# A change to a kernel

A Trainium2 kernel in raw Bass. Each change is traced through the code before it is run; then its result is given, and at the end why.

## The inputs

The reference program's inputs, by name, type and shape:

~~~text
x: float32 [4, 512, 512]
fside_BxSxS_0: float32 [4, 512, 512]
cond_512: float32 [4, 128]
L0_cond_w: float32 [512]
L0_cond_u: float32 [512]
L0_attn_Wq: float32 [512, 512]
L0_attn_Wk: float32 [512, 512]
L0_attn_Wv: float32 [512, 512]
L0_attn_Wg: float32 [512, 512]
L0_attn_Wo: float32 [512, 512]
L0_attn_gamma: float32 [512]
L0_attn_beta: float32 [512]
L0_cond2_w: float32 [512]
L0_cond2_u: float32 [512]
L0_ffn_gate_weight: float32 [16, 512]
L0_ffn_e_score_correction_bias: float32 [16]
L0_ffn_gate_proj: float32 [16, 352, 512]
L0_ffn_up_proj: float32 [16, 352, 512]
L0_ffn_down_proj: float32 [16, 512, 352]
L0_ffn_shared_gate_w: float32 [704, 512]
L0_ffn_shared_up_w: float32 [704, 512]
L0_ffn_shared_down_w: float32 [512, 704]
L1_cond_w: float32 [512]
L1_cond_u: float32 [512]
L1_attn_W_in: float32 [2192, 512]
L1_attn_W_theta: float32 [32, 512]
L1_attn_W_lambda: float32 [16, 512]
L1_attn_W_out: float32 [512, 1024]
L1_attn_B_bias: float32 [1, 64]
L1_attn_C_bias: float32 [1, 64]
L1_attn_A_log: float32 [16]
L1_attn_D_param: float32 [16]
L1_attn_dt_bias: float32 [16]
L1_cond2_w: float32 [512]
L1_cond2_u: float32 [512]
L1_ffn_gate_w: float32 [2048, 512]
L1_ffn_up_w: float32 [2048, 512]
L1_ffn_down_w: float32 [512, 2048]
~~~

## The kernel

This version passes the check below. Parts that the changes do not touch are left out, as marked.

~~~python
from contextlib import ExitStack
import concourse.bass as bass
from concourse import mybir
import numpy as np
F32 = mybir.dt.float32
F32R = mybir.dt.float32r
BF16 = mybir.dt.bfloat16
U32 = mybir.dt.uint32
ALU = mybir.AluOpType
ACT = mybir.ActivationFunctionType
AX = mybir.AxisListType
P = 128
NB, T, D = 4, 512, 512
NC = D // P
NT = T // P
# ... lines 16 to 23 left out
TOPK = 6
SLOTS, HALF = 256, 128
NWH = NB * T * TOPK // SLOTS
NHF = (NB * T * TOPK + NE * (HALF - 1)) // HALF - 2 * NWH
NTL = NWH + NHF
# ... lines 29 to 32 left out
SH, SP_, SN = 16, 64, 64
# ... lines 34 to 42 left out
    def __init__(self, sem, per, unit=1, before=0):
        self.sem, self.per, self.unit, self.before = sem, per, unit, before
    def at(self, b, k):
        return (b * self.per + k + self.before) * self.unit
# ... lines 47 to 59 left out
        row, at, size = np.arange(P), np.arange(P // 2), 1 << i
# ... lines 61 to 85 left out
    at, n = {}, 0
    for k, v in parts.items():
        at[k] = (n, v.shape[1])
# ... lines 89 to 101 left out
def build(nc, A, out, scratch_fq, scratch_mx):
# ... lines 103 to 113 left out
    with ctx:
# ... lines 115 to 118 left out
        def series(name, steps, once=False):
            sem = ctx.enter_context(nc.semaphore(name))
            return [Event(sem, 0 if once else steps, 1, i) for i in range(steps)]
        banks = [ctx.enter_context(nc.psum_tensor(f"bank{i}", [P, 512], F32)) for i in range(8)]
        def bank(i, rows=P):
            return banks[i][0:rows, :]
        passed = ctx.enter_context(nc.semaphore("passed"))
        def hold(eng):
            eng.sem_inc(passed, 1)
        const = sb("const", ctab.shape[1])
        def cst(name, rows=P):
            a, n = cat[name]
            return const[0:rows, a:a + n]
        eps_ln, eps_rms, one = (const[:, cat["eps"][0] + i:cat["eps"][0] + i + 1] for i in range(3))
        xT = sb("xT", NC * T)
        hT = sb("hT", NC * T)
# ... lines 135 to 157 left out
        csl = carve(NT * SH)
        eL = carve(NT * SH)
        ecs = carve(NT * SH)
        dend = carve(NT * SH)
        ncs = carve(NT * SH)
# ... lines 163 to 169 left out
        NTK = NT * TOPK
        at0 = pos[0] - NB * NT - 8 - 2 * NB * NTK - NC - 4 - 5 * NT * SH
        sel_slot = small[:, at0:at0 + NB * NTK]
        sel_e = small[:, at0 + 96:at0 + 96 + NB * NTK]
        base = small[:, at0 + 192:at0 + 192 + NE]
        slot_u = [small[:, at0 + 208 + i * NTK:at0 + 208 + (i + 1) * NTK].bitcast(U) for i in range(2)]
# ... lines 176 to 178 left out
        def w(a, n, parts=P):
            assert a + n <= WCOLS, (a, n)
            return work[0:parts, a:a + n]
        RCOLS = 12288
        parts = sb("parts", RCOLS)
        big = parts[:, :]
# ... lines 185 to 191 left out
        setup_pe, wo_beta = series("setup_pe", 2, once=True)
        setup_act, wo_scaled = series("setup_act", 2, once=True)
# ... lines 194 to 196 left out
        r_half, r_scan, r_done = series("r_dve", 3)
        r_ek, r_eu, r_eu2 = series("r_act", 3)
# ... lines 199 to 204 left out
        x2_ready = ev("x2_ready", NT)
        sig2 = ev("sig2", NT)
        h2_ready = ev("h2_ready", NT)
# ... lines 208 to 238 left out
        ln_mean, ln_var, m_logit, m_pref = series("row_pe", 4)
        ln_sd, m_score = series("row_act", 2)
        *h1_ready, m_mask, m_slot = series("row_dve", NC + 2)
# ... lines 242 to 253 left out
        ids_put = [ev(f"ids_put{i}", NTK, 16) for i in range(2)]
        relaid = ev("relaid", 0, 16)
        e_tab, e_phys, *e_pad = series("e_tab", 5, once=True)
# ... lines 257 to 269 left out
        e_y = ev("e_y", 2)
# ... lines 271 to 273 left out
        y_acc = ev("y_acc", NB * NTK)
        y_sum = ev("y_sum", NT)
        y_tr = ev("y_tr", NT)
        ld_xb = ev("ld_xb", 1, 16)
        ld_r2 = ev("ld_r2", 1, 16)
        ld_r3 = ev("ld_r3", 1, 16)
        ld_sm = ev("ld_sm", 1, 16)
        ld_sw = ev("ld_sw", 4, 16)
# ... lines 282 to 288 stand in the diff
        s_xg = ev("s_xg", NT)
        s_csb = ev("s_csb", NT * 4)
        s_exp = ev("s_exp", NT * 4)
        s_free = ev("s_free", NT)
        s_m = ev("s_m", NT * 4)
        s_yd = ev("s_yd", NT)
# ... lines 295 to 322 left out
        def ch(ap, c):
            return ap[:, c * T:(c + 1) * T]
        def r3(ap, n):
            return ap.rearrange("p (a n) -> p a n", n=n)
        def tile_of(x, k):
            return x[:, 0:NC * T].rearrange("p (c t) -> p c t", c=NC)[:, :, k * P:(k + 1) * P]
# ... lines 329 to 331 left out
        tot, at = [], 0
# ... lines 333 to 337 left out
        Am = [w(6144, 2048), big[:, 0:2048]]
# ... lines 339 to 351 left out
        shw = [big[:, 2048 + j * (GUW + DW):2048 + (j + 1) * (GUW + DW)] for j in range(ST)]
# ... lines 353 to 357 left out
        fch = [big[:, 11264 + s * T:11264 + (s + 1) * T] for s in range(2)]
        LEVEL_PIECES = [{i: 6 + 4 * c + n for n, i in enumerate((0, 1, 4, 5))} for c in range(NC - 1)] + [{3: 18, 4: 19}]
# ... lines 360 to 377 left out
        hg = [r3(big[:, a:a + 2 * D], D) for a in (768, 9408)]
        yo = [w(14848 + s * 1024, 1024) for s in range(2)]
        xt = [r3(xT[:, s * 1024:(s + 1) * 1024], SLOTS) for s in range(2)]
        einter = [hT[:, s * 768:(s + 1) * 768] for s in range(2)]
        esg = big[:, 0:768]
# ... lines 383 to 386 left out
        pin = [big[:, PQ + s * 512:PQ + (s + 1) * 512] for s in range(NIN)]
        pq = [big[:, PQ + 2048 + s * 512:PQ + 2560 + s * 512] for s in range(2)]
        pt_ = [big[:, PQ + 3072 + s * 512:PQ + 3584 + s * 512] for s in range(2)]
        pv = [big[:, PQ + 4096 + s * 512:PQ + 4608 + s * 512] for s in range(NQV)]
        pm = [big[:, PQ + 5632 + s * 512:PQ + 6144 + s * 512] for s in range(NQV)]
        pamx = [big[:, PQ + 7168 + s * 64:PQ + 7232 + s * 64] for s in range(NQV)]
        NFQ, NMX = 26, 48
        NPREP = NFQ + NMX
# ... lines 395 to 401 stand in the diff
        wm6 = w(14912, 1024).rearrange("p (c o) -> p c o", c=NC)
        ynT = w(0, 8 * T)
        ynT8 = ynT.rearrange("p (i t) -> p i t", i=8)
        xh = [w(4096 + k * 1024, 1024) for k in range(NT)]
        o = 8192
        Xd = w(o, 1024)
# ... lines 408 to 411 left out
        state = w(o + 4096, 1024, SN)
        tm = w(13312, NT * 3 * SH).rearrange("p (k a h) -> p k a h", k=NT, a=3)
        Btm = w(13504, NT * SN).rearrange("p (k n) -> p k n", k=NT)
        Gm = w(13760, NT * P).rearrange("p (k n) -> p k n", k=NT)
        Dx = w(16320, 1024)
        BCn = small2[0:SN, 0:2 * T].rearrange("p (a t) -> p a t", a=2)
# ... lines 418 to 423 left out
        bsq = w(o, 2 * T, SN).rearrange("p (a t) -> p a t", a=2)
        brs = w(14912, 2 * T, SN).rearrange("p (a t) -> p a t", a=2)
        th = w(o + 1024, T, SN)
        ang = w(o + 1536, T, SN)
        trg = w(o + 2048, 2 * T, SN).rearrange("p (a t) -> p a t", a=2)
        nrd = w(o + 3072, 2 * T, SN).rearrange("p (a t) -> p a t", a=2)
# ... lines 430 to 435 left out
        fw = [big[:, s * 6144:(s + 1) * 6144].rearrange("p (m c o) -> p m c o", m=3, c=4) for s in range(2)]
# ... lines 437 to 450 left out
        LAST = NTL - 3
# ... lines 452 to 463 left out
        def _(sp):
            for dst, src in ((const[:, :], A["consts"]), (condT, A["condT"]),
                             (wu, A["wu"]), (gwT, A["gwT"]),
                             (gate_bias, A["gate_bias"].rearrange("(a n) -> a n", a=1).to_broadcast([P, NE])),
                             (bcb, A["bc_bias"]), (alog, A["A_log"].rearrange("(a n) -> a n", n=1)),
                             (dtb, A["dt_bias"].rearrange("(a n) -> a n", n=1)),
                             (Dbc, A["D_param"].rearrange("(a n) -> a n", a=1).to_broadcast([P, SH]))):
# ... lines 471 to 504 left out
            def store_r(m):
                b, _, c = unit_of(m)
                sp.wait_ge(r_done.sem, r_done.at(m, 1))
                for g in range(2):
                    sp.dma_start(d_r[b, g][:, c, :], ch(R[g], c)).then_inc(st_r[m % 2].sem, 16)
# ... lines 510 to 542 left out
            def first_tiles():
                sp.wait_ge(e_tab.sem, e_tab.at(0, 1))
                for i in range(2):
                    sp.wait_ge(ids_put[i].sem, ids_put[i].at(1, NTK))
# ... lines 547 to 575 left out
            def load_batch(b):
                sp.dma_start(r3(xb[:, :], T), d_x[b]).then_inc(ld_xb.sem, 16)
# ... lines 578 to 585 left out
            for j in range(NTL):
# ... lines 587 to 603 left out
                if j == NTL - 2:
# ... lines 605 to 610 left out
                    for m in (2, 3, 1):
                        sp.dma_start(wzx[:, m, :, :], scratch_fq[m]).then_inc(ld_sw.sem, 16)
                for jj in ([j - 1] if j else []) + ([j] if j == NTL - 1 else []):
                    sp.wait_ge(e_y.sem, e_y.at(jj, 2))
# ... lines 615 to 617 left out
            sp.dma_start(wm6, scratch_fq[6][:, :, 0:256]).then_inc(ld_sm.sem, 16)
            for b in range(NB):
                for m in (2, 0, 1, 3) if b else (0,):
# ... lines 621 to 624 left out
                    sp.dma_start(wzx[:, m, :, :], scratch_fq[m]).then_inc(ld_sw.sem, 16)
                if b == 0:
                    sp.wait_ge(y_sum.sem, y_sum.at(0, NT))
                for m in range(2):
                    sp.dma_start(wout[:, m, :, :], scratch_fq[4 + m]).then_inc(ld_so.sem, 16)
                if b:
                    load_r3(b)
                    sp.wait_ge(x4_ready.sem, x4_ready.at(b - 1, NC))
                    sp.dma_start(out[b - 1], r3(X2[(b - 1) % 2][:, :], T)).then_inc(stored.sem, 16)
                for ib in range(FB):
                    s = ib % 2
                    if ib == 0:
                        sp.wait_ge(s_xz.sem, s_xz.at(b, NT * 4))
# ... lines 638 to 642 left out
                    if ib == 1 and b + 1 < NB:
                        load_batch(b + 1)
                        sp.dma_start(wm6, scratch_fq[6][:, :, 0:256]).then_inc(ld_sm.sem, 16)
            for oc in range(NC):
                sp.wait_ge(x4_ready.sem, x4_ready.at(NB - 1, oc + 1))
                sp.dma_start(out[NB - 1][:, oc, :], ch(X2[(NB - 1) % 2], oc)).then_inc(stored.sem, 16)
            sp.wait_ge(stored.sem, 16 * (NB - 1 + NC))
        @block.tensor
        def _(pe):
            pe.wait_ge(ld_const.sem, 16 * 9)
            idn = cst("ident")
            pe.matmul(bank(0)[:, 0:NB], cst("ones"), condT, start=True, stop=True).then_inc(setup_pe.sem, 1)
# ... lines 655 to 764 left out
            def attention_out(b):
                pe.wait_ge(y_evac.sem, y_evac.at(b * NC + NC - 1, 1))
                pe.matmul(bank(0), cst("avg_d"), ch(yT, NC - 1), start=False, stop=True).then_inc(ln_mean.sem, 1)
# ... lines 768 to 781 left out
            def route_and_share(b):
# ... lines 783 to 805 left out
                for j in range(ST):
# ... lines 807 to 814 left out
                    if j == (0 if b == NB - 1 else 1):
                        pe.wait_ge(m_mask.sem, m_mask.at(b, 1))
                        pe.matmul(bank(7)[:, 64:128], cst("tri"), rk[:, 448:512], start=True, stop=True)
                        pe.matmul(bank(7)[:, 128:192], cst("ones"), rk[:, 448:512], start=True, stop=True)\
# ... lines 819 to 822 left out
            for b in range(NB):
# ... lines 824 to 828 left out
                for k in range(NC):
                    if k == NC - 1:
                        pe.wait_ge(h0_ready.sem, h0_ready.at(b, 2))
                    for m in PIECES[:2]:
                        mm = pe.matmul(bank(PB0[m]), gw[:, m, k, :], ch(hT, k), start=(k == 0), stop=(k == NC - 1))
# ... lines 834 to 845 left out
            def expert_x(j):
# ... lines 847 to 849 left out
                for s in subs(j):
                    if j:
                        pe.wait_ge(e_xt.sem, e_xt.at(j - 1, s + 1))
                    for c in range(NC):
                        mm = pe.transpose(bank(XB[s])[:, c * P:(c + 1) * P], hg[j % 2][:, s, c * P:(c + 1) * P], idn)
# ... lines 855 to 865 left out
            def half_turn(j):
                pe.wait_ge(e_int.sem, j + 1)
                for m in range(EC):
                    n = min(P, EI - m * P)
                    mm = pe.transpose(bank(XB[1])[0:n, m * P:(m + 1) * P], erow(j)[:, m * P:m * P + n], idn)
                mm.then_inc(e_row.sem, 1)
            def expert_down(j):
# ... lines 873 to 877 left out
                for s in subs(j):
                    if j:
                        pe.wait_ge(e_y.sem, e_y.at(j - 1, s + 1))
# ... lines 881 to 886 left out
            def prep_transpose(i):
# ... lines 888 to 890 left out
                for c in range(4):
                    mm = pe.transpose(bank(QB_)[:, c * P:(c + 1) * P], pq[i % 2][:, c * P:(c + 1) * P], idn)
# ... lines 893 to 896 left out
            for j in range(NTL):
# ... lines 898 to 919 left out
                if j + 1 < NTL:
# ... lines 921 to 924 left out
                    expert_down(j - 1)
                for i in prep_tiles(j - 1)[1:]:
                    prep_transpose(i)
            expert_down(NTL - 1)
            def combine(b, k):
                pe.wait_ge(y_sum.sem, y_sum.at(b, k + 1))
# ... lines 931 to 958 stand in the diff
                            mm = pe.matmul(bank(3 + q, SN), cst("avg_n", SN), bsq[:, q, :], start=True, stop=True)
# ... lines 960 to 972 stand in the diff
                            tk = slice(kk * P, (kk + 1) * P)
                            for a, src in enumerate((gmt, bet, cst_)):
                                pe.transpose(bank(2)[:, (kk * 3 + a) * SH:(kk * 3 + a + 1) * SH], src[:, tk],
                                             idn[0:SH, 0:SH])
                            pe.transpose(bank(3)[:, kk * SN:(kk + 1) * SN], BCn[:, 0, tk], idn[0:SN, 0:SN])
                        pe.matmul(bank(4)[:, 0:NT * SH], cst("ones", SH), dl, start=True, stop=True)\
                          .then_inc(s_tm.sem, 1)
                        for kk in range(NT):
                            tk = slice(kk * P, (kk + 1) * P)
                            mm = pe.matmul(bank(5)[:, tk], BCn[:, 0, tk], BCn[:, 1, tk], start=True, stop=True)
                        mm.then_inc(s_cb.sem, 1)
                    if i >= 2:
                        pe.wait_ge(s_silu.sem, s_silu.at(b, i - 1))
                    for kk in range(NC):
                        mm = pe.matmul(bank(6 + i % 2), ch(hT, kk)[:, k * P:(k + 1) * P], wzx[:, m, kk, :],
                                       start=(kk == 0), stop=(kk == NC - 1))
# ... lines 989 to 994 stand in the diff
                        pe.wait_ge(x3_ready.sem, x3_ready.at(b, NT))
                    if t == 3:
                        pe.wait_ge(f_vx.sem, f_vx.at(b, t))
                    for c in range(NC):
                        mm = pe.transpose(bank(dst)[:, c * P:(c + 1) * P], ch(hT, c)[:, t * P:(t + 1) * P], idn)
                    mm.then_inc(f_tx.sem, 1)
                def xq_transpose(t):
# ... lines 1002 to 1006 left out
                    for c in range(NC):
                        mm = pe.transpose(bank(6)[:, c * P:(c + 1) * P], fqx[t % 2][:, c * P:(c + 1) * P], idn)
# ... lines 1009 to 1021 left out
                def y_transposes(k):
                    pe.wait_ge(s_yn.sem, s_yn.at(b, k + 1))
                    for i in range(8):
                        mm = pe.transpose(bank(2 + i // 4)[:, (i % 4) * P:(i % 4 + 1) * P],
                                          Yt[k % 2][:, i * P:(i + 1) * P], idn)
                    mm.then_inc(s_tr.sem, 1)
                def out_project(k, half):
# ... lines 1029 to 1034 left out
                    for oc in range(2 * half, 2 * half + 2):
                        for i in range(8):
                            mm = pe.matmul(bank(7)[:, oc * P:(oc + 1) * P], wout[:, i // 4, i % 4, oc * P:(oc + 1) * P],
                                           ynT8[:, i, k * P:(k + 1) * P], start=(i == 0), stop=(i == 7))
                    if half:
                        mm.then_inc(s_out.sem, 1)
                for k in range(NT):
# ... lines 1042 to 1044 left out
                    for h in range(2):
                        col = slice(h * 512, (h + 1) * 512)
                        mm = pe.matmul(bank(h), cst("shift"), xh[k][:, col], start=True, stop=(k == 0))
                        if k:
                            mm = pe.matmul(bank(h), cst("edge"), xh[k - 1][:, col], start=False, stop=True)
# ... lines 1050 to 1067 left out
                    else:
                        pe.wait_ge(s_tmc.sem, s_tmc.at(b, 1))
                    for h in range(2):
                        mm = pe.matmul(bank(2 + h), BCn[:, 1, t], state[:, h * 512:(h + 1) * 512],
# ... lines 1072 to 1079 left out
                    if k < NT - 1:
                        pe.wait_ge(s_xdec.sem, s_xdec.at(b, k + 1))
                        for h in range(2):
                            mm = pe.matmul(bank(4 + h, SN), Btm[:, k, :], Xd[:, h * 512:(h + 1) * 512],
# ... lines 1084 to 1092 left out
                def f_transposes(i):
# ... lines 1094 to 1098 left out
                    for c in range(4):
                        mm = pe.transpose(bank(6)[:, c * P:(c + 1) * P], fq[i % 2][:, c * P:(c + 1) * P], idn)
# ... lines 1101 to 1159 left out
        def _(act):
# ... lines 1161 to 1167 left out
            def sigmoids0(b):
# ... lines 1169 to 1171 left out
                for c in range(NC):
                    act.activation(ch(hT, c), ch(X1[b % 2], c), ACT.Sigmoid).then_inc(sig0.sem, 1)
# ... lines 1174 to 1218 left out
            def y_out(u):
                act.wait_ge(g_y.sem, g_y.at(u, 1))
                act.activation(ch(yT, u % NC), bank(6), ACT.Copy).then_inc(y_evac.sem, 1)
            for b in range(NB):
# ... lines 1223 to 1255 left out
                for c in range(NC):
                    act.wait_ge(ln_cent.sem, ln_cent.at(b, c + 1))
                    act.activation(ch(ysq, c), ch(yT, c), ACT.Square).then_inc(ln_sq.sem, 1)
# ... lines 1259 to 1262 left out
                for c in range(NC):
                    act.wait_ge(x1a.sem, x1a.at(b, c + 1))
                    act.activation(ch(H1[b], c), ch(X1[b % 2], c), ACT.Sigmoid).then_inc(sig1.sem, 1)
# ... lines 1266 to 1274 left out
                for j in range(ST):
# ... lines 1276 to 1278 left out
                    act.activation(sgt[j % 2], bank(4), ACT.Silu).then_inc(m_silu.sem, 1)
# ... lines 1280 to 1299 left out
            def expert_y(j):
                for s in subs(j):
# ... lines 1302 to 1306 left out
                    act.activation(yo[j % 2][:, s * D:(s + 1) * D], bank(s), ACT.Copy)\
                       .then_inc(e_y.sem, 2 // len(subs(j)))
# ... lines 1309 to 1314 left out
            for j in range(NTL):
# ... lines 1316 to 1318 left out
                if half_tile(j):
                    act.activation(esg[:, 0:EI], bank(4)[:, 0:EI], ACT.Silu).then_inc(e_silu.sem, 2)
                else:
                    act.activation(esg[:, 0:2 * SLOTS], bank(4), ACT.Silu).then_inc(e_silu.sem, 1)
# ... lines 1323 to 1326 left out
                if not half_tile(j):
                    act.wait_ge(e_up.sem, e_up.at(j, 1))
                    act.activation(esg[:, 2 * SLOTS:3 * SLOTS], bank(5)[:, 0:SLOTS], ACT.Silu).then_inc(e_silu.sem, 1)
                for i in prep_tiles(j):
                    scale_groups(i)
                if j + 1 < NTL:
# ... lines 1333 to 1337 left out
                    prep_out(i)
                if j:
                    expert_y(j - 1)
                for i in prep_tiles(j - 1)[1:]:
                    prep_out(i)
            expert_y(NTL - 1)
# ... lines 1344 to 1351 stand in the diff
                for i in range(2):
                    q = act.activation(bsq[:, i, :], bank(i, SN), ACT.Square)
                q.then_inc(s_sq.sem, 1)
                act.activation(th, bank(2, SN), ACT.Copy)
                act.activation(lamt, bank(2)[96:96 + SH, :], ACT.Sigmoid).then_inc(s_th.sem, 1)
                act.wait_ge(s_v.sem, s_v.at(b, 1))
# ... lines 1358 to 1386 stand in the diff
                        h = k * SH + g * 4 + hh
                        q = act.activation(Md[g][:, hh * P:(hh + 1) * P], bank(CB[g])[:, hh * P:(hh + 1) * P],
                                           ACT.Exp, bias=ncs[:, h:h + 1])
                    q.then_inc(s_exp.sem, 1)
                def normalise(k):
                    act.wait_ge(s_yr.sem, s_yr.at(b, k + 1))
                    act.activation(Yt[k % 2], Yt[k % 2], ACT.Copy, scale=ss[:, 2:3]).then_inc(s_yn.sem, 1)
                def sigmoid3(k):
                    act.wait_ge(x3_ready.sem, x3_ready.at(b, k + 1))
                    act.activation(tile_of(hT, k), tile_of(X2[b % 2], k), ACT.Sigmoid).then_inc(sig3.sem, 1)
                def y_evacuate(k):
                    act.wait_ge(s_tr.sem, s_tr.at(b, k + 1))
                    for i in range(2):
                        q = act.activation(ynT8[:, 4 * i:4 * i + 4, k * P:(k + 1) * P], r3(bank(2 + i), P), ACT.Copy)
# ... lines 1401 to 1421 left out
                for i in range(FB * NT + 1):
# ... lines 1423 to 1427 left out
                    if i < FB * NT:
# ... lines 1429 to 1431 left out
                        act.activation(fs[i % 2], bank(4), ACT.Silu).then_inc(f_silu.sem, 1)
# ... lines 1433 to 1442 left out
        def _(pool):
# ... lines 1444 to 1448 left out
            for b in range(NB):
# ... lines 1450 to 1466 left out
                for i in range(NTK):
                    tk = b * NT + i // TOPK
# ... lines 1469 to 1472 left out
            for j in range(NTL):
# ... lines 1474 to 1482 left out
            def collect(b):
                for n in range(NTK):
                    k = b * NTK + n
                    if b:
                        pool.wait_ge(y_acc.sem, k - NYG + 1)
                    pool.indirect_dma_start(yg[k % NYG] if b else yg0[k], None, d_y,
# ... lines 1489 to 1491 left out
            pool.wait_ge(st_y[0].sem, 16 * ((NTL + 1) // 2))
            pool.wait_ge(st_y[1].sem, 16 * (NTL // 2))
            collect(0)
            for b in range(NB):
                def per_head(dst, src, factor):
                    rows = dst.shape[0]
                    f3 = factor.unsqueeze(2).to_broadcast([rows, SH, SP_])
                    return pool.tensor_tensor(r3(dst, SP_), r3(src, SP_), f3, ALU.mult)
                pool.wait_ge(s_tmc.sem, s_tmc.at(b, 1))
                pool.wait_ge(s_silu.sem, s_silu.at(b, NT * 4))
                per_head(Xg[0], xh[0], tm[:, 0, 0, :]).then_inc(s_gx.sem, 1)
                for k in range(NT):
# ... lines 1504 to 1506 left out
                    per_head(Dx, xh[k], Dbc).then_inc(s_dx.sem, 1)
                    if k < NT - 1:
                        pool.wait_ge(s_xg.sem, s_xg.at(b, k + 1))
                        per_head(Xd, Xg[k % 2], dend[:, hs]).then_inc(s_xdec.sem, 1)
                        per_head(Xg[(k + 1) % 2], xh[k + 1], tm[:, k + 1, 0, :]).then_inc(s_gx.sem, 1)
                        pool.wait_ge(s_yo.sem, s_yo.at(b, k + 1))
                        per_head(state, state, eL[0:SN, hs]).then_inc(s_sdec.sem, 1)
# ... lines 1514 to 1517 left out
        def _(dve):
            tt, ts, stt = dve.tensor_tensor, dve.tensor_scalar, dve.scalar_tensor_tensor
# ... lines 1520 to 1638 left out
            def attention(b):
# ... lines 1640 to 1697 left out
                for c in range(NC):
                    tt(ch(yT, c), ch(yT, c), bank(0), ALU.subtract).then_inc(ln_cent.sem, 1)
# ... lines 1700 to 1704 left out
                def gate1(c):
                    dve.wait_ge(sig1.sem, sig1.at(b, c + 1))
                    tt(ch(H1[b], c), ch(H1[b], c), ch(R[1], c), ALU.mult).then_inc(h1_ready[c].sem, 1)
# ... lines 1708 to 1721 left out
            def route(b):
# ... lines 1723 to 1757 left out
                ts(mask, rnk, TOPK - 0.5, None, ALU.is_lt).then_inc(m_mask.sem, 1)
# ... lines 1759 to 1785 left out
            def place(b):
# ... lines 1787 to 1800 left out
                if b >= 2:
                    dve.wait_ge(ids_put[b % 2].sem, ids_put[b % 2].at(0, NTK))
# ... lines 1803 to 1828 left out
            def tile_tables(whole, wend, oend, wskip, row, orow):
# ... lines 1830 to 1857 left out
                dve.tensor_copy(tile_tab[1][:, 0:NTL], tq).then_inc(e_tab.sem, 1)
            def slot_table(whole, wend, oend, wskip, row, orow):
# ... lines 1860 to 1872 left out
                for dst, coef in ((edge, row), (off, shift), (odd_off, odd_shift)):
                    tt(r3(picked, NE), r3(own, NE), coef.unsqueeze(1).to_broadcast(dims), ALU.mult)
# ... lines 1875 to 1888 left out
            for b in range(NB):
# ... lines 1890 to 1926 left out
                for oc in range(NC):
                    tt(ch(x, oc), ch(x, oc), bank(oc), ALU.add).then_inc(x1b.sem, 1)
# ... lines 1929 to 1931 left out
            def block_scales(i):
# ... lines 1933 to 1937 left out
                if i < NFQ:
                    ts(amx[:, nbk:2 * nbk], amx[:, 0:nbk], low, top, ALU.max, ALU.mult)
                else:
                    ts(amx[:, nbk:2 * nbk], amx[:, 0:nbk], top, low, ALU.mult, ALU.max)
# ... lines 1942 to 1948 left out
            def round_blocks(i):
                v, m, amx = pv[i % NQV], pm[i % NQV], pamx[i % NQV]
                dve.wait_ge(prep_a.sem, i + 1)
                if i < NFQ:
                    ts(v, v, MAGIC - 8.0, MAGIC + 7.0, ALU.max, ALU.min)
# ... lines 1954 to 1956 left out
                    stt(out=r3(pq[i % 2], P), in0=r3(v, P), scalar=MAGIC, in1=bcast(amx[:, 4:8], P),
                        op0=ALU.subtract, op1=ALU.mult).then_inc(prep_q.sem, 1)
                else:
                    ts(m.bitcast(U32), m.bitcast(U32), 0x7F800000, 0x00400000, ALU.bitwise_and, ALU.bitwise_or)
# ... lines 1961 to 1963 left out
                    stt(out=v, in0=m, scalar=E4M3_LOW, in1=v, op0=ALU.max, op1=ALU.subtract, reverse1=True)
# ... lines 1965 to 1970 left out
            for j in range(NTL):
# ... lines 1972 to 1978 left out
                    tt(einter[j % 2][:, 2 * SLOTS:3 * SLOTS], esg[:, 2 * SLOTS:3 * SLOTS], bank(5)[:, SLOTS:2 * SLOTS],
                       ALU.mult)
                    tt(einter[j % 2][:, 0:2 * SLOTS], esg[:, 0:2 * SLOTS], bank(6), ALU.mult).then_inc(e_int.sem, 1)
                for r in ratio_steps(j):
                    ratio_step(r)
                for i in prep_tiles(j):
# ... lines 1985 to 1992 stand in the diff
                    else:
                        dve.wait_ge(y_rows[n // 4].sem, 16 * 4)
                    src = yg[n % NYG] if b else yg0[n]
                    if c == 0:
                        if k >= 2 or b:
                            dve.wait_ge(y_tr.sem, y_tr.at(b, k - 1))
                        q = ts(yacc[k % 2], src, wsel[:, n:n + 1], None, ALU.mult)
                    else:
                        q = stt(out=yacc[k % 2], in0=src, scalar=wsel[:, n:n + 1], in1=yacc[k % 2],
# ... lines 2002 to 2023 stand in the diff
                dve.wait_ge(s_raw.sem, s_raw.at(b, 1))
                ts(vt, vt, dtb, None, ALU.add)
                dve.drain()
                stt(out=nab, in0=vt, scalar=-1.0, in1=vt, op0=ALU.mult, op1=ALU.min).then_inc(s_v.sem, 1)
                dve.wait_ge(s_ln.sem, s_ln.at(b, 1))
                stt(out=dtt, in0=vt, scalar=0.0, in1=nab, op0=ALU.max, op1=ALU.add)
                dve.drain()
                ts(eat, dtt, negA, None, ALU.mult).then_inc(s_dt.sem, 1)
# ... lines 2032 to 2034 left out
                for k in range(NT):
                    t = slice(k * P, (k + 1) * P)
                    dve.tensor_tensor_scan(cst_[:, t], one[0:SH, :].to_broadcast([SH, P]), eat[:, t], 0.0,
                                           ALU.mult, ALU.add)
                ts(lamt, lamt, -1.0, 1.0, ALU.mult, ALU.add)
                dve.drain()
                tt(lamt, lamt, dtt, ALU.mult)
                for k in range(NT):
                    ts(dl[:, k * SH:(k + 1) * SH], cst("ident")[0:SH, 0:SH], cst_[:, (k + 1) * P - 1:(k + 1) * P],
                       None, ALU.mult)
                dve.drain().then_inc(s_cs.sem, 1)
# ... lines 2046 to 2048 left out
                tt(th, th, bank(5, SN), ALU.mult)
                dve.drain()
                dve.tensor_tensor_scan(ang, one[0:SN, :].to_broadcast([SN, T]), th, 0.0, ALU.mult, ALU.add)
                dve.drain()
                inv = 1.0 / (2.0 * np.pi)
                ts(nrd[:, 0, :], ang, inv, None, ALU.mult)
                ts(nrd[:, 1, :], ang, inv, 0.25, ALU.mult, ALU.add)
                dve.drain()
                ts(nrd[:, :, :], nrd[:, :, :], MAGIC, MAGIC, ALU.add, ALU.subtract)
                dve.drain()
                ang2 = ang.unsqueeze(1).to_broadcast([SN, 2, T])
# ... lines 2060 to 2064 left out
                ts(trg[:, 1, :], trg[:, 1, :], float(np.pi / 2), None, ALU.add)
                dve.drain()
                ts(nrd[:, :, :], trg[:, :, :], 3.1415925, -3.1415925, ALU.min, ALU.max).then_inc(s_ang.sem, 1)
# ... lines 2068 to 2070 left out
                for i in range(2):
                    tt(BCn[:, i, :], bank(i, SN), brs[:, i, :], ALU.mult)
                dve.drain()
                for i in range(2):
                    q = ts(BCn[:, i, :], BCn[:, i, :], bcb[:, i:i + 1], None, ALU.add)
                q.then_inc(s_bcn.sem, 1)
                dve.wait_ge(s_perm.sem, s_perm.at(b, 1))
                dve.wait_ge(s_sin.sem, s_sin.at(b, 1))
                for i in range(2):
                    tt(bsq[:, i, :], bank(i, SN), trg[:, 0, :], ALU.mult)
# ... lines 2081 to 2097 stand in the diff
                dve.tensor_copy(csh, cst_)
                dve.drain()
                for n in range(3):
                    q = tt(cs3[32 * n:32 * n + SH], csh.unsqueeze(1).to_broadcast([SH, 4, T]),
                           bcast(cst("every4", SH), T), ALU.mult)
                    if n < 2:
                        tt(csr, csr if n else cst_, csh, ALU.subtract)
                        dve.drain()
                        dve.tensor_copy(csh, csr)
# ... lines 2107 to 2112 stand in the diff
                        dve.wait_ge(ld_r3.sem, 16 * (b + 1))
                    dve.wait_ge(sig3.sem, sig3.at(b, k + 1))
                    tt(tile_of(hT, k), tile_of(hT, k), tile_of(R[3], k), ALU.mult).then_inc(h_tile.sem, 1)
                def residual_tile(k):
                    dve.wait_ge(s_out.sem, s_out.at(b, k + 1))
                    tt(tile_of(X2[b % 2], k), tile_of(X2[b % 2], k), r3(bank(7), P), ALU.add).then_inc(x3_ready.sem, 1)
                for k in range(NT):
                    def masked(g):
                        dve.wait_ge(s_exp.sem, s_exp.at(b, k * 4 + g + 1))
                        m3 = r3(Md[g], P)
                        stt(out=m3, in0=m3, scalar=10000.0, in1=Gm[:, k, :].unsqueeze(1).to_broadcast([P, 4, P]),
# ... lines 2124 to 2130 left out
                    for h in range(2):
                        tt(r3(Xd[:, h * 512:(h + 1) * 512], SP_), r3(bank(h), SP_),
                           bcast(tm[:, k, 1, h * 8:(h + 1) * 8], SP_), ALU.mult)
# ... lines 2134 to 2157 left out
                    tt(r3(y, P), r3(y, P), ynT8[:, :, k * P:(k + 1) * P], ALU.mult).then_inc(s_y.sem, 1)
                    if k < NT - 1:
                        dve.wait_ge(s_sdec.sem, s_sdec.at(b, k + 1))
                        dve.wait_ge(s_st.sem, s_st.at(b, k + 1))
                        for h in range(2):
                            st = state[:, h * 512:(h + 1) * 512]
                            q = tt(st, st, bank(4 + h, SN), ALU.add)
# ... lines 2165 to 2169 left out
                def quantise_x(t, src=7):
# ... lines 2171 to 2176 left out
                    tt(v, v, m, ALU.subtract)
# ... lines 2178 to 2188 left out
                for i in range(FB * NT):
# ... lines 2190 to 2199 left out
                    if b + 1 < NB and i >= 4 and i % 2 and i < 13:
                        weigh(b + 1, (i - 5) // 2)
                    if b + 1 < NB and i >= 7 and i % 2 and i < 15:
                        add_routed(b + 1, (i - 7) // 2)
                    if b + 1 < NB and i >= 8 and i % 2 == 0 and i < 16:
                        gate2(b + 1, (i - 8) // 2)
                for oc in range(NC):
                    dve.wait_ge(f_down.sem, f_down.at(b, FB - 1 + oc + 1))
                    x = ch(X2[b % 2], oc)
# ... lines 2209 to 2267 left out
~~~

## The check

Each version is built for the chip and then run in the instruction-level simulator with its race detector on. The run must end, and the outputs must be finite and agree with the reference within bounds. A version can fail by a data race, a semaphore race, a deadlock, NaN or inf, wrong values, a read of memory that it has not written, or a refusal by the build. The simulator fills memory that was never written with NaN and refuses most reads of bytes that still belong to an earlier tile.

## Change 1, to the kernel above

~~~diff
--- before.py
+++ after.py
@@ -282,7 +282,7 @@
         ld_so = ev("ld_so", 2, 16)
         s_proj, s_ms, s_dtavg, s_perm, s_tm, s_cb = series("s_set_pe", 6)
         s_raw, s_sq, s_th, s_ln, s_rms, s_ea, s_sin, s_exps = series("s_set_act", 8)
-        s_v, s_dt, s_cs, s_ang, s_bcn, s_rope, s_tmc, s_cst = series("s_set_dve", 8)
+        s_v, s_dt, s_cs, s_ang, s_bcn, s_rope, s_cst, s_tmc = series("s_set_dve", 8)
         s_xz = ev("s_xz", NT * 4)
         s_silu = ev("s_silu", NT * 4)
         s_shift = ev("s_shift", NT)
@@ -395,7 +395,10 @@
         X2 = [R[0], xT]
         xb = R[1]
         yg = [w(s * 512, 512) for s in range(4)] + [w(14144, 512), small2[:, 2048:2560]]
-        yg0 = [w(s * 512, 512) for s in range(NTK)]
+        yg0 = [w(s * 512, 512) for s in range(TOPK)] + [w(8192 + s * 512, 512) for s in range(9)]\
+            + [w(a, 512) for a in (14144, 15936, 16448)] + [big[:, 8192 + s * 512:8704 + s * 512] for s in range(6)]
+        MS_AT, PERM_AT, TM_AT = (5, 2), (11, 8), (13, 10)
+        SIN_AT, EXPS_AT = (9, 6), (15, 13)
         yacc = [w(13120 + s * 512, 512) for s in range(2)]
         wzx = big[:, 0:8192].rearrange("p (m c o) -> p m c o", m=4, c=NC)
         wout = big[:, 8192:12288].rearrange("p (m c o) -> p m c o", m=2, c=4)
@@ -931,28 +934,42 @@
                 if k:
                     pe.wait_ge(x2_ready.sem, x2_ready.at(b, k))
                 for c in range(NC):
-                    mm = pe.transpose(bank(7)[:, c * P:(c + 1) * P], yacc[k % 2][:, c * P:(c + 1) * P], idn)
+                    mm = pe.transpose(bank(7 if b else 4)[:, c * P:(c + 1) * P], yacc[k % 2][:, c * P:(c + 1) * P], idn)
                 mm.then_inc(y_tr.sem, 1)
+            def small_of_tile(k):
+                pe.wait_ge(h2_ready.sem, h2_ready.at(0, k + 1))
+                for i, (a, n) in enumerate(((0, 64), (64, 64), (128, 128))):
+                    for c in range(NC):
+                        mm = pe.matmul(bank(i, n)[:, k * P:(k + 1) * P], wm6[:, c, a:a + n],
+                                       ch(hT, c)[:, k * P:(k + 1) * P], start=(c == 0), stop=(c == NC - 1))
+                return mm
             pe.wait_ge(prep_c.sem, NPREP)
-            for k in range(NT):
-                combine(0, k)
+            combine(0, 0)
+            pe.wait_ge(ld_sm.sem, ld_sm.at(0, 1))
+            pe.wait_ge(e_y.sem, e_y.at(NTL - 1, 2))
+            small_of_tile(0)
+            pe.wait_ge(ld_sw.sem, ld_sw.at(0, 4))
             for b in range(NB):
-                pe.wait_ge(h2_ready.sem, h2_ready.at(b, NT))
-                pe.wait_ge(ld_sm.sem, ld_sm.at(b, 1))
-                if b == 0:
-                    pe.wait_ge(e_y.sem, e_y.at(NTL - 1, 2))
-                for i, (a, n) in enumerate(((0, 64), (64, 64), (128, 128))):
-                    if b:
+                if b:
+                    pe.wait_ge(h2_ready.sem, h2_ready.at(b, NT))
+                    pe.wait_ge(ld_sm.sem, ld_sm.at(b, 1))
+                    for i, (a, n) in enumerate(((0, 64), (64, 64), (128, 128))):
                         pe.wait_ge(x4_ready.sem, x4_ready.at(b - 1, i + 1))
-                    for k in range(NC):
-                        mm = pe.matmul(bank(i, n), wm6[:, k, a:a + n], ch(hT, k), start=(k == 0), stop=(k == NC - 1))
-                mm.then_inc(s_proj.sem, 1)
-                if b:
+                        for k in range(NC):
+                            mm = pe.matmul(bank(i, n), wm6[:, k, a:a + n], ch(hT, k),
+                                           start=(k == 0), stop=(k == NC - 1))
+                    mm.then_inc(s_proj.sem, 1)
                     pe.wait_ge(x4_ready.sem, x4_ready.at(b - 1, NC))
-                pe.wait_ge(ld_sw.sem, ld_sw.at(b, 4))
+                    pe.wait_ge(ld_sw.sem, ld_sw.at(b, 4))
                 for i in range(NT * 4):
                     k, m = i // 4, (2, 3, 0, 1)[i % 4]
-                    if i == 2:
+                    if b == 0 and 1 <= i < NT:
+                        combine(0, i)
+                    if b == 0 and i == NT - 1:
+                        for kk in range(1, NT):
+                            mm = small_of_tile(kk)
+                        mm.then_inc(s_proj.sem, 1)
+                    if i == MS_AT[b > 0]:
                         pe.wait_ge(s_sq.sem, s_sq.at(b, 1))
                         hold(pe)
                         for q in range(2):
@@ -960,13 +977,13 @@
                         mm.then_inc(s_ms.sem, 1)
                         pe.wait_ge(s_dt.sem, s_dt.at(b, 1))
                         pe.matmul(bank(5, SN), cst("avg_h", SH), dtt, start=True, stop=True).then_inc(s_dtavg.sem, 1)
-                    if i == 8:
+                    if i == PERM_AT[b > 0]:
                         pe.wait_ge(s_bcn.sem, s_bcn.at(b, 1))
                         hold(pe)
                         for q in range(2):
                             mm = pe.matmul(bank(q, SN), cst("rope", SN), BCn[:, q, :], start=True, stop=True)
                         mm.then_inc(s_perm.sem, 1)
-                    if i == 10:
+                    if i == TM_AT[b > 0]:
                         pe.wait_ge(s_rope.sem, s_rope.at(b, 1))
                         hold(pe)
                         for kk in range(NT):
@@ -989,6 +1006,7 @@
                     mm.then_inc(s_xz.sem, 1)
                 pe.wait_ge(s_silu.sem, s_silu.at(b, NT * 4))
                 pe.wait_ge(s_cst.sem, s_cst.at(b, 1))
+                pe.wait_ge(s_tmc.sem, s_tmc.at(b, 1))
                 def x_transpose(t, dst=7):
                     pe.wait_ge(h_tile.sem, h_tile.at(b, t + 1))
                     if t == 2:
@@ -1344,8 +1362,18 @@
             def sigmoid2(b, k):
                 act.wait_ge(x2_ready.sem, x2_ready.at(b, k + 1))
                 act.activation(tile_of(hT, k), tile_of(X2[b % 2], k), ACT.Sigmoid).then_inc(sig2.sem, 1)
+            def silus(b, i):
+                k, h = i // 4, i % 2
+                act.wait_ge(s_xz.sem, s_xz.at(b, i + 1))
+                if i % 4 < 2:
+                    q = act.activation(xh[k][:, h * 512:(h + 1) * 512], bank(6 + h), ACT.Silu)
+                else:
+                    q = act.activation(ynT8[:, 4 * h:4 * h + 4, k * P:(k + 1) * P], r3(bank(6 + h), P), ACT.Silu)
+                q.then_inc(s_silu.sem, 1)
             for k in range(NT):
                 sigmoid2(0, k)
+                if k < NT - 1:
+                    silus(0, k)
             for b in range(NB):
                 act.wait_ge(s_proj.sem, s_proj.at(b, 1))
                 act.activation(vt, bank(2)[64:64 + SH, :], ACT.Copy).then_inc(s_raw.sem, 1)
@@ -1358,29 +1386,23 @@
                 act.activation(nab, nab, ACT.Exp)
                 act.drain()
                 act.activation(nab, nab, ACT.Ln, bias=one[0:SH, :]).then_inc(s_ln.sem, 1)
-                for i in range(NT * 4):
-                    if i == 2:
+                for i in range(0 if b else NT - 1, NT * 4):
+                    if i == MS_AT[b > 0]:
                         act.wait_ge(s_ms.sem, s_ms.at(b, 1))
                         for q in range(2):
                             mm = act.activation(brs[:, q, :], bank(3 + q, SN), ACT.Sqrt, bias=eps_rms[0:SN, :])
                         mm.then_inc(s_rms.sem, 1)
                         act.wait_ge(s_cs.sem, s_cs.at(b, 1))
                         act.activation(eat, eat, ACT.Exp).then_inc(s_ea.sem, 1)
-                    if i == 6:
+                    if i == SIN_AT[b > 0]:
                         act.wait_ge(s_ang.sem, s_ang.at(b, 1))
                         act.activation(trg[:, :, :], nrd[:, :, :], ACT.Sin).then_inc(s_sin.sem, 1)
-                    if i == 13:
+                    if i == EXPS_AT[b > 0]:
                         act.wait_ge(s_tmc.sem, s_tmc.at(b, 1))
                         act.activation(eL, csl, ACT.Exp)
                         act.activation(dend, dend, ACT.Exp)
                         act.activation(r3(ecs, SH), tm[:, :, 2, :], ACT.Exp).then_inc(s_exps.sem, 1)
-                    k, h = i // 4, i % 2
-                    act.wait_ge(s_xz.sem, s_xz.at(b, i + 1))
-                    if i % 4 < 2:
-                        q = act.activation(xh[k][:, h * 512:(h + 1) * 512], bank(6 + h), ACT.Silu)
-                    else:
-                        q = act.activation(ynT8[:, 4 * h:4 * h + 4, k * P:(k + 1) * P], r3(bank(6 + h), P), ACT.Silu)
-                    q.then_inc(s_silu.sem, 1)
+                    silus(b, i)
                 def decay_exp(k, g):
                     act.wait_ge(s_csb.sem, s_csb.at(b, k * 4 + g + 1))
                     for hh in range(4):
@@ -1985,8 +2007,8 @@
                     round_blocks(i)
                     if i + 2 < NPREP:
                         block_scales(i + 2)
-            def weigh(b, k):
-                for c in range(TOPK):
+            def weigh(b, k, choices=range(TOPK)):
+                for c in choices:
                     n = b * NTK + k * TOPK + c
                     if b:
                         dve.wait_ge(y_rows[n % NYG].sem, 16 * (n // NYG + 1))
@@ -2002,22 +2024,24 @@
                                 op0=ALU.mult, op1=ALU.add)
                     q.then_inc(y_acc.sem, 1)
                     dve.drain()
-                dve.sem_inc(y_sum.sem, 1)
+                if TOPK - 1 in choices:
+                    dve.sem_inc(y_sum.sem, 1)
             def add_routed(b, k):
                 if k == 0:
                     dve.wait_ge(ld_xb.sem, 16 * (b + 1))
                 dve.wait_ge(y_tr.sem, y_tr.at(b, k + 1))
-                tt(tile_of(X2[b % 2], k), tile_of(xb, k), r3(bank(7), P), ALU.add).then_inc(x2_ready.sem, 1)
+                tt(tile_of(X2[b % 2], k), tile_of(xb, k), r3(bank(7 if b else 4), P), ALU.add).then_inc(x2_ready.sem, 1)
             def gate2(b, k):
                 if k == 0:
                     dve.wait_ge(ld_r2.sem, 16 * (b + 1))
                 dve.wait_ge(sig2.sem, sig2.at(b, k + 1))
                 tt(tile_of(hT, k), tile_of(hT, k), tile_of(R[2], k), ALU.mult).then_inc(h2_ready.sem, 1)
             for k in range(NT):
-                weigh(0, k)
-                add_routed(0, k)
+                weigh(0, k, range(TOPK // 2))
                 if k:
                     gate2(0, k - 1)
+                weigh(0, k, range(TOPK // 2, TOPK))
+                add_routed(0, k)
             gate2(0, NT - 1)
             dve.drain()
             for b in range(NB):
@@ -2081,17 +2105,6 @@
                     tt(BCn[:, i, :], BCn[:, i, :], trg[:, 1, :], ALU.mult)
                 dve.drain()
                 tt(BCn[:, :, :], BCn[:, :, :], bsq[:, :, :], ALU.add).then_inc(s_rope.sem, 1)
-                dve.wait_ge(s_tm.sem, s_tm.at(b, 1))
-                dve.tensor_copy(tm[:, :, :, :], bank(2)[:, 0:NT * 3 * SH].rearrange("p (k a h) -> p k a h", k=NT, a=3))
-                dve.tensor_copy(Btm[:, :, :], bank(3)[:, 0:NT * SN].rearrange("p (k n) -> p k n", k=NT))
-                dve.tensor_copy(csl, bank(4)[:, 0:NT * SH])
-                dve.memset(state[:, :], 0.0)
-                dve.drain()
-                ts(r3(ncs, SH), tm[:, :, 2, :], -1.0, None, ALU.mult)
-                tt(r3(dend, SH), r3(csl, SH), tm[:, :, 2, :], ALU.subtract).then_inc(s_tmc.sem, 1)
-                dve.drain()
-                dve.wait_ge(s_cb.sem, s_cb.at(b, 1))
-                tt(Gm[:, :, :], r3(bank(5), P), cst("tri").unsqueeze(1).to_broadcast([P, NT, P]), ALU.mult)
                 dve.memset(gla[0:96, 0:4 * T // 2], 0.0)
                 if b == 0:
                     dve.tensor_copy(sel4, cst("four", 96).unsqueeze(2).to_broadcast([96, 4, P]))
@@ -2107,6 +2120,18 @@
                         dve.drain()
                 q.then_inc(s_cst.sem, 1)
                 dve.drain()
+                dve.wait_ge(s_tm.sem, s_tm.at(b, 1))
+                dve.tensor_copy(tm[:, :, :, :], bank(2)[:, 0:NT * 3 * SH].rearrange("p (k a h) -> p k a h", k=NT, a=3))
+                dve.tensor_copy(Btm[:, :, :], bank(3)[:, 0:NT * SN].rearrange("p (k n) -> p k n", k=NT))
+                dve.tensor_copy(csl, bank(4)[:, 0:NT * SH])
+                dve.memset(state[:, :], 0.0)
+                dve.drain()
+                ts(r3(ncs, SH), tm[:, :, 2, :], -1.0, None, ALU.mult)
+                tt(r3(dend, SH), r3(csl, SH), tm[:, :, 2, :], ALU.subtract)
+                dve.drain()
+                dve.wait_ge(s_cb.sem, s_cb.at(b, 1))
+                tt(Gm[:, :, :], r3(bank(5), P), cst("tri").unsqueeze(1).to_broadcast([P, NT, P]), ALU.mult)\
+                    .then_inc(s_tmc.sem, 1)
                 dve.wait_ge(s_exps.sem, s_exps.at(b, 1))
                 def gate3(k):
                     if k == 0:
~~~

### Trace

1. Hunks in order.
 - `s_set_dve`: swaps the last two steps, so `s_cst` is step 6 and `s_tmc` is step 7.
 - `yg0`: 24 buffers moved, some of them into `big`. The position tuples `MS_AT`, `PERM_AT`, `TM_AT`, `SIN_AT` and `EXPS_AT` are new.
 - PE: `combine` uses bank 4 for b=0, `small_of_tile` writes banks 0 to 2 per 128 columns, and combines 1 to 3 move into the projection loop.
 - PE: set-up matmuls move to new indices, and a `s_tmc` wait is added after the loop.
 - ACT: `silus` is a helper. Three of its calls run between the `sigmoid2` calls, and the b=0 loop starts at 3.
 - DVE: `weigh` is split in halves with `gate2` between them, and `add_routed` reads bank 4 for b=0.
 - DVE: the tm block moves after the cs3 block, and `s_tmc` moves to the `Gm` product.

2. Series counting. `at(b, k)` gives `b*8 + 1 + i`. The increments per batch now run v, dt, cs, ang, bcn, rope, then `q.then_inc(s_cst.sem, 1)`, then Gm `.then_inc(s_tmc.sem, 1)`. So cst is 7 and tmc is 8 in batch 0, which matches the new name order. Only DVE's printed lines increment this series.

3. Layout of `yg0`. The count is 6+9+3+6 = 24 = NTK. Columns in `work` are 0..3072, 8192..12800, 14144..14656 and 15936..16960; in `big` they are 8192..11264. The upper end 16960 lies below Dx's 17344, so `w` does not assert. `yacc` is 13120..14144 and `wm6` is 14912..15936, so neither is touched.

4. Do earlier owners still use those bytes when the gathers land? `yo` is 14848..16896 and overlaps entries 16 and 17. The pool waits on both `st_y` semaphores at their full counts before `collect(0)`. In `big`, `hg[1]` (9408..10432) is overlapped; PE's reads of it precede the last `expert_down`, `e_y` and `st_y`. `pm` and `pamx` may overlap too, since PQ is hidden. Their DVE reads precede `prep_q`, the PE transposes and `prep_out`. ACT issues the printed `prep_out` calls before `expert_y(NTL-1)`, and the Trainium skill gives ScalarE as strict FIFO. The chain holds.

5. Who overwrites the gathered rows? `wout` is `big` 8192..12288, and SP has `sp.wait_ge(y_sum.sem, y_sum.at(0, NT))` before loading it. `wzx` ends at 8192. Early `silus(0,0)` and `silus(0,1)` write xh[0], 4096..5120, where no row now lies. `silus(0,2)` writes ynT blocks at 0, 512, 1024 and 1536, each 128 wide, over entries 0 to 3. Those belong to tile 0, read by `weigh(0,0)`; `sigmoid2(0,2)`, already past on ACT, waited for `x2_ready` 3, which DVE raises later. Entries 6 to 14 lie under bsq and th, written only after `s_proj`, hence after every weigh.

6. Does the interleaved start deadlock? By hand:
 - DVE does weigh(0,0), y_sum=1; PE combine(0,0), y_tr=1; add_routed, x2_ready=1; ACT sigmoid2(0,0).
 - DVE does half of weigh(0,1). With k=1 there is no y_tr wait. Then gate2(0,0), h2_ready=1.
 - PE runs small_of_tile(0) and i=0 (bank 6), s_xz=1; ACT silus(0,0).
 - PE i=1 runs combine(0,1), needing y_sum 2 and x2_ready 1, then bank 7, s_xz=2. DVE gives x2_ready=2; ACT runs sigmoid2(0,1) and silus(0,1).
 - PE i=2 runs combine(0,2), needing y_sum 3. weigh(0,2) waits only y_tr 1; gate2(0,1) needs sig2 2. Then s_silu≥1 and s_xz=3.
 - PE i=3 runs combine(0,3), then small tiles 1 to 3 needing h2_ready 4. gate2(0,3) needs sigmoid2(0,3), behind silus(0,2), which needs s_xz 3. That is already met.
 - `s_proj` rises, and i=3 needs s_silu 2. No cycle.

7. Could PE wait on `ld_sw` for a load that itself waits on y_sum? The m=0 load precedes SP's `y_sum` wait, so the fourth increment does not need the combines. Lines 621 to 624 are left out.

8. Middle trips, b=0.
 - PE i=4 needs s_silu 3, given by silus(0,2).
 - At i=5 PE needs s_sq and s_dt. ACT issues s_sq and s_ln before silus(0,3), so both come.
 - ACT at 5 waits s_ms and s_cs, then at 9 s_ang. PE at 10 needs s_silu 9, done before ACT's Sin wait.
 - PE at 11 waits s_bcn, which needs s_rms from ACT's step 5. At 13 it waits s_rope, fed by s_perm and s_sin.
 - DVE does cst, then waits s_tm and s_cb, both from PE's 13. ACT at 15 waits s_tmc.
 - For b>0 the positions are the old 2, 8, 10 and 6, 13. PE's i=10 waits only s_rope among set-up steps, and DVE's cst block has no printed wait on ACT's 13. The loop ends.

9. PSUM. Bank 4 was read by the expert Silu. That read precedes the einter products, `e_int` and the final down projection; the wait in `expert_down` is on hidden lines. Later combines wait `x2_ready.at(b, k)`, after the DVE read. The mean-square matmul on banks 3 and 4 comes after h2_ready 4, which follows add_routed(0,3). Banks 0 and 1 are covered by the `e_y` wait before small_of_tile(0). Does `start=True` on tile 1 destroy tile 0? The Trainium skill's PSUM page says first_mm clears bits, not data; tile 0's group is already closed, so its columns survive. ACT reads these banks after `s_proj` only.

10. hT. `small_of_tile(k)` and i=0..3 read tile columns set by gate2(0,k). i=0..3 use tile 0 only; i=4 uses tile 1, after h2_ready 4. `sigmoid2` writes other columns meanwhile. Matmul output `bank(i, n)[:, k*P:(k+1)*P]` is 128 fp32, within a bank.

11. Split weigh. c=3 reads yacc written at c=2, with a `dve.drain()` between. `TOPK - 1 in choices` raises y_sum once per tile. For later batches the default range(6) keeps the old behaviour.

12. The moved DVE block. Btm, tm, csl, state, ncs and dend are drained before the Gm product that raises s_tmc, so the pool, ACT and PE all see them. PE also gets an explicit s_tmc wait. Gm itself has the later s_exps wait before use. tm, Btm and Gm (13312..14272) cover old yacc, whose PE reads ended before s_proj.

13. What guarded the cs3 block before? It ran after waits on s_tm and s_cb; now it may run while PE reads gmt, bet, cst_, dl and BCn. It writes gla, csh, csr, cs3 and sel4. Does any share bytes with those PE operands? Apart from BCn's, their addresses are left out, so no collision can be shown. cst_ is only read by both, the cs3 block and PE.

14. Weighing. Printed lines show a consistent order, no cycle and ordered buffer reuse. The riskiest visible access is the set of rows in `big` 8192..11264, closed by the pool's `st_y` waits before and SP's `y_sum` wait after. The remaining exposure is the hidden addresses of gla and csh; if they overlapped, a data race would come first. A pass is the more likely outcome.

Verdict before the run: it passes the check (chance of passing: 77 in 100).

### Result

The version passed the check.

## Why change 1 passed

A near version failed with a data race:

~~~text
RaceCondition: Single-core race (core 0)
READ(sb_small) without proper synchronization with prior op WRITE(sb_small) which is DVE instruction #2309, but this READ is only synchronized with DVE instructions through #2306.
Prior Instruction I-23005 : DVE TensorCopy out=[dt.float32@sb_small_set+301:[[1024, 128], [1, 64]]] in=[dt.float32@bank4_set:[[512, 128], [1, 64]]] 
Current Instruction I-15944 : ACT Activation wait:S[s_set_dve]>=7 out=[dt.float32@sb_small_set+365:[[1024, 128], [1, 64]]] in=[dt.float32@sb_small_set+301:[[1024, 128], [1, 64]], 0, 1, 0] func=ActivationFunctionType.Exp 
~~~

From that version to this one:

~~~diff
--- before.py
+++ after.py
@@ -283,5 +283,5 @@
         s_proj, s_ms, s_dtavg, s_perm, s_tm, s_cb = series("s_set_pe", 6)
         s_raw, s_sq, s_th, s_ln, s_rms, s_ea, s_sin, s_exps = series("s_set_act", 8)
-        s_v, s_dt, s_cs, s_ang, s_bcn, s_rope, s_tmc, s_cst = series("s_set_dve", 8)
+        s_v, s_dt, s_cs, s_ang, s_bcn, s_rope, s_cst, s_tmc = series("s_set_dve", 8)
         s_xz = ev("s_xz", NT * 4)
         s_silu = ev("s_silu", NT * 4)
@@ -1007,4 +1007,5 @@
                 pe.wait_ge(s_silu.sem, s_silu.at(b, NT * 4))
                 pe.wait_ge(s_cst.sem, s_cst.at(b, 1))
+                pe.wait_ge(s_tmc.sem, s_tmc.at(b, 1))
                 def x_transpose(t, dst=7):
                     pe.wait_ge(h_tile.sem, h_tile.at(b, t + 1))
@@ -2127,8 +2128,9 @@
                 dve.drain()
                 ts(r3(ncs, SH), tm[:, :, 2, :], -1.0, None, ALU.mult)
-                tt(r3(dend, SH), r3(csl, SH), tm[:, :, 2, :], ALU.subtract).then_inc(s_tmc.sem, 1)
+                tt(r3(dend, SH), r3(csl, SH), tm[:, :, 2, :], ALU.subtract)
                 dve.drain()
                 dve.wait_ge(s_cb.sem, s_cb.at(b, 1))
-                tt(Gm[:, :, :], r3(bank(5), P), cst("tri").unsqueeze(1).to_broadcast([P, NT, P]), ALU.mult)
+                tt(Gm[:, :, :], r3(bank(5), P), cst("tri").unsqueeze(1).to_broadcast([P, NT, P]), ALU.mult)\
+                    .then_inc(s_tmc.sem, 1)
                 dve.wait_ge(s_exps.sem, s_exps.at(b, 1))
                 def gate3(k):
~~~

The most fragile spot is one counter shared by two events whose order changed. `series` numbers steps by their place in the list, and `at(b, k)` turns that place into a value. DVE now raises `q.then_inc(s_cst.sem, 1)` before the `Gm` product raises `s_tmc`. With the names listed as `s_cst, s_tmc`, batch 0 gives `s_cst` 7 and `s_tmc` 8, matching the increments.

The near version kept `s_tmc, s_cst` while its `tm` block also came last. There `s_tmc.at(0, 1)` was 7, so the `s_cst` increment satisfied it. The message shows this: ACT's Exp with `S[s_set_dve]>=7` reads `sb_small_set+301`, ordered with DVE only through #2306, while the copy from `bank4` into those bytes is #2309. In code these are `act.activation(eL, csl, ACT.Exp)` and `dve.tensor_copy(csl, bank(4)[:, 0:NT * SH])`. That instruction 2306 is the `s_cst` producer is likely, not printed.

PE's wait for `s_cst` now proves only value 7, so the added `pe.wait_ge(s_tmc.sem, s_tmc.at(b, 1))` covers the `tm` block. Raising `s_tmc` on `Gm`, after the drain, also lets the later `s_exps` wait cover `Gm`. The deciding rule, place in the list equals order of increments, comes from the code.

On a chip. No chip run of this version is shown, and a pass in the simulator leaves that open.

The trace in hindsight. Step 2 decided it, recounting `s_cst` as 7 and `s_tmc` as 8; step 12 closed the data behind them.

Step 1 is false in "24 buffers moved": the first six entries of `yg0` keep their columns, `w(s * 512, 512)`, so 18 of the 24 move.

Step 5 is false in "Entries 6 to 14 lie under bsq and th": those two cover columns 8192..9728, entries 6 to 8. Columns on to 12800 meet `ang`, `trg`, `nrd` and the start of `state`.

Step 6 is false in "weigh(0,2) waits only y_tr 1": it also has `dve.wait_ge(y_rows[n // 4].sem, 16 * 4)`, with n 12 to 17, so indices 3 and 4.

Step 13's doubt about the unseen addresses of `gla` and `csh` is answered for the simulator: no race was reported. Steps 4, 7, 9 and 13 leaned partly on left-out lines.

To carry over. When a block that raises one step of a shared counter moves past another step, recount each step's place in the list against the order of the increments, and recheck what each wait on the steps that changed value now proves.
